# A change to a kernel

A Trainium2 kernel in raw Bass. Each change is traced through the code before it is run; then its result is given, and at the end why.

## The inputs

The reference program's inputs, by name, type and shape:

~~~text
x: float32 [3125, 256]
src: int32 [50000]
dst: int32 [50000]
edge_weight: float32 [50000]
L0_gnn_W_static: float32 [3, 64, 64]
L0_gnn_b_static: float32 [3, 64]
L0_gnn_W1: float32 [256, 128]
L0_gnn_b1: float32 [128]
L0_gnn_W2: float32 [128, 64]
L0_gnn_b2: float32 [64]
L0_gnn_W_aggr: float32 [256, 256]
L0_gnn_b_aggr: float32 [256]
L0_ffn_gate_w: float32 [256, 8]
L0_ffn_gate_b: float32 [8]
L0_ffn_w1: float32 [8, 256, 1024]
L0_ffn_b1: float32 [8, 1024]
L0_ffn_w2: float32 [8, 1024, 256]
L0_ffn_b2: float32 [8, 256]
L1_gnn_W1: float32 [256, 256]
L1_gnn_b1: float32 [256]
L1_gnn_W2: float32 [256, 256]
L1_gnn_b2: float32 [256]
L1_gnn_gamma: float32 [256]
L1_gnn_beta: float32 [256]
L1_ffn_gamma: float32 [256]
L1_ffn_beta: float32 [256]
L1_ffn_Wr: float32 [256, 8]
L1_ffn_br: float32 [8]
L1_ffn_W1: float32 [8, 256, 512]
L1_ffn_b1: float32 [8, 512]
L1_ffn_W2: float32 [8, 512, 256]
L1_ffn_b2: float32 [8, 256]
~~~

## The kernel

This version passes the check below. Parts that the changes do not touch are left out, as marked.

~~~python
from contextlib import ExitStack, contextmanager
import concourse.bass as bass
from concourse import mybir
F32 = mybir.dt.float32
BF16 = mybir.dt.bfloat16
F16 = mybir.dt.float16
I32 = mybir.dt.int32
U32 = mybir.dt.uint32
ALU = mybir.AluOpType
ACT = mybir.ActivationFunctionType
AX = mybir.AxisListType
N, D, E = 3125, 256, 50000
P = 125
T = N // P
NB = T * T
EC = E // P
C0 = 64
# ... lines 18 to 35 left out
    def sem(name):
        sems.append(nc.alloc_semaphore(name=unique(name)))
        return sems[-1]
# ... lines 39 to 44 left out
J = 18
# ... lines 46 to 58 left out
def sort_edges(nc, g):
    ROWS, B = E // P, 4
    Q = ROWS // B
# ... lines 62 to 65 left out
    with stage(nc) as (ctx, sem):
        sb = lambda n, s, d: ctx.enter_context(nc.sbuf_tensor(unique(n), s, d))
        bank = [ctx.enter_context(nc.psum_tensor(unique(f"bank_a{k}"), [128, 512], F32)) for k in range(8)]
        ids_i, w = sb("ids_i", [Q, 2, B * P], I32), sb("w_a", [Q, B * P], F32)
        ids, part = sb("ids", [Q, 2, B * P], F32), sb("part_a", [Q, 2, B * P], F32)
# ... lines 71 to 85 left out
        x, stats, small = g.x_in, sb("stats0", [P, T, 6], F32), sb("small0", [P, 4, T], F32)
        rest = sb("left0", [P, T, C0], F32)
        HID, BOTH, CHUNK = 128, D + C0, 5
# ... lines 89 to 91 left out
        skip, both = sb("skip_a", [P, 2 * CHUNK, D], F32), sb("both_a", [P, 2, T, C0], F32)
# ... lines 93 to 98 left out
        bucket_read, hot_ready, based = sem("bucket_read"), sem("hot_ready_a"), sem("based")
        pair_ready, pair_used = sem("pair_ready"), sem("pair_used")
        placed_ready, placed_sum = sem("placed_ready"), sem("placed_sum")
        rows_done, var_ready, rstd_ready, scale_ready = (sem(k) for k in ("rows_done0", "var_ready0", "rstd_ready0", "scale_ready0"))
        cleared, nn_in = sem("cleared_a"), sem("nn_in")
# ... lines 104 to 106 left out
        normal, part_ready, rest_ready = sem("normal"), sem("part_ready0"), sem("rest_ready0")
# ... lines 108 to 118 left out
        with nc.Block() as block:
            @block.sync
            def _(sp):
# ... lines 122 to 128 left out
                sp.wait_ge(cleared, 1)
                sp.dma_start(low[C0:128, 0:D], g.L0_gnn_W_aggr[C0:128, :]).then_inc(nn_in, 16)
                sp.dma_start(low[0:C0, D:BOTH], g.L0_gnn_W_static[0]).then_inc(nn_in, 16)
                for m in range(T // CHUNK):
                    sp.wait_ge(nn_out_read, (m + 1) * CHUNK)
                    r = m % 2 * CHUNK
                    move(sp, g.skip[:, m * CHUNK:(m + 1) * CHUNK, :], skip[:, r:r + CHUNK, :], skip_out[m % 2])
# ... lines 136 to 140 left out
            def _(pool):
                G = nc.gpsimd
                for out, pattern, base, by_lane in ((limits, [[P, T]], 0, 0), (nth_row, [[1, J]], 0, 0),
                                                    (row_no, [[1, B]], 0, B), (tile_no, [[1, T]], 1, 0)):
                    G.iota(out[:], pattern=pattern, base=base, channel_multiplier=by_lane,
                           allow_small_or_imprecise_dtypes=True).then_inc(consts, 1)
                G.memset(low[:], 0.0).then_inc(cleared, 1)
                G.memset(ones16[:], 1.0).then_inc(ones_set, 1)
                pool.wait_ge(ones_set, 1)
                G.affine_select(out=tri[:], in_=ones16[0:P, 0:P], compare_op=ALU.is_gt, fill=0.0, base=0,
                                pattern=[[1, P]], channel_multiplier=-1).then_inc(consts, 1)
# ... lines 152 to 162 stand in the diff
                A = nc.scalar
                act.dma_start(ids_i[:, 0, :], by_row(g.src)).then_inc(src_in, 16)
                weights = row_field[:].rearrange("q f b e -> q f (b e)")[:, W0:W0 + 3, :]
                act.wait_ge(w_in, 16)
                A.copy(weights[:, 0], w[:]).then_inc(weight_part, 1)
                for k in range(1, 3):
                    act.wait_ge(weight_left, k)
                    A.copy(weights[:, k], left[:]).then_inc(weight_part, 1)
                for n, f in enumerate((SRC, DST, W0, W0 + 1, W0 + 2)):
                    act.wait_ge(selected, n + 3)
                    A.copy(field[:, :, :, f, :], per_tile(f)[:, :, :, None].to_broadcast([P, J, T, 2])).then_inc(field_ready, 1)
                root(nc, act, small[:, 1, :], small[:, 3, :], var_ready, rstd_ready)
                act.wait_ge(scale_ready, 1)
# ... lines 176 to 191 stand in the diff
                    for t in range(t0, t0 + k):
                        act.wait_ge(nn_out, t + 1)
                        if t >= 2 * CHUNK:
                            act.wait_ge(skip_out[t // CHUNK % 2], t // (2 * CHUNK) * 32)
                        A.copy(skip[:, t % (2 * CHUNK), :], bank[7][0:P, 0:D])
                        A.copy(both[:, :, t, :], bank[7][0:P, D:D + 2 * C0].rearrange("p (a c) -> p a c", a=2)
                               ).then_inc(nn_out_read, 1)
                act.wait_ge(pair_used, J)
                for b in range(4, 7):
                    keep_slots(A.copy, b)
            @block.tensor
            def _(pe):
# ... lines 204 to 226 left out
                mm.then_inc(based, 1)
                def turn_two(q):
                    t0, k = TWOS[q]
                    pe.wait_ge(normal, t0 + k)
# ... lines 231 to 254 left out
                def beside(n):
# ... lines 256 to 258 left out
                    elif k == 1:
                        hidden_two(q)
# ... lines 261 to 267 stand in the diff
                for j in range(J):
                    pe.wait_ge(pair_ready, 2 * j + 2)
                    for d in range(T):
                        slot = (j - FROM) * (T // STRETCH) + d // STRETCH
                        while d % STRETCH == 0 and begun < pieces and begun * slots < pieces * (slot + 1):
                            beside(begun)
                            begun += 1
# ... lines 275 to 284 left out
            def _(dve):
# ... lines 286 to 297 left out
                V.tensor_scalar_add(part[:], part[:], ROUND).then_inc(dve_step, 1)
# ... lines 299 to 304 left out
                tiles = row_field[:, SRC_TILE:SRC_TILE + 2].rearrange("q f b e -> q f (b e)")
                V.tensor_scalar(tiles, part[:], -ROUND, 1.0, ALU.add, ALU.add).then_inc(tiles_ready, 1)
                dve.wait_ge(weight_part, 1)
                weights = row_field[:].rearrange("q f b e -> q f (b e)")[:, W0:W0 + 3, :]
                V.tensor_tensor(left[:], w[:], weights[:, 0], ALU.subtract).then_inc(weight_left, 1)
# ... lines 310 to 314 left out
                V.tensor_tensor(left[:], left[:], weights[:, 1], ALU.subtract).then_inc(weight_left, 1)
# ... lines 316 to 327 left out
                for t in range(T):
                    V.bn_stats(stats[:, t, :], x[:, t, :]).then_inc(rows_done, 1)
                dve.wait_ge(rows_done, T)
# ... lines 331 to 337 left out
                V.scalar_tensor_tensor(out=var, in0=var, scalar=1.0 / D, in1=dif, op0=ALU.mult,
                                       op1=ALU.add).then_inc(var_ready, 1)
                dve.wait_ge(hot_ready, J // SIX)
# ... lines 341 to 348 left out
                dve.wait_ge(based, 1)
# ... lines 350 to 375 left out
                for j in range(1, J):
                    rank_of(j)
                    if j >= 2:
# ... lines 379 to 384 stand in the diff
                dve.wait_ge(pair_used, J)
                for b in range(4):
# ... lines 387 to 402 left out
def rank_edges(nc, g):
    G = 16
# ... lines 405 to 407 left out
    with stage(nc) as (ctx, sem):
# ... lines 409 to 414 left out
        ones_nb, before, rest = (scratch([P, P], BF16) for _ in range(3))
        hot, junk = scratch([P, G, 2, HB], BF16), scratch([P, 2, 2, HB], BF16)
        rank = scratch([P, G], F32)
        most, one = scratch([P, 1], F32), scratch([1, 2], F32)
# ... lines 419 to 424 left out
        with nc.Block() as block:
            @block.sync
            def _(sp):
                sp.dma_start(src_i, g.src.rearrange("(p t) -> p t", p=P)).then_inc(edges_in, 16)
                sp.dma_start(dst_i, g.dst.rearrange("(p t) -> p t", p=P)).then_inc(edges_in, 16)
                sp.dma_start(tmp, g.edge_weight.rearrange("(p t) -> p t", p=P)).then_inc(edges_in, 16)
                sp.wait_ge(ranked, 1)
                sp.dma_start(g.edge_rec, rec.rearrange("p t k -> p (t k)")).then_inc(edges_out, 16)
                sp.dma_start(g.edge_key, keyp).then_inc(edges_out, 16)
                sp.dma_start(g.edge_rank, ranks).then_inc(edges_out, 16)
                sp.wait_ge(edges_out, 48)
            @block.gpsimd
            def _(pool):
                pool.iota(iota_nb, pattern=[[HB, 2], [1, HB]], base=0, channel_multiplier=0,
                          allow_small_or_imprecise_dtypes=True).then_inc(consts, 1)
                pool.memset(ones_nb, 1.0).then_inc(ones_set, 1)
                pool.wait_ge(ones_set, 1)
                pool.affine_select(out=before, in_=ones_nb, compare_op=ALU.is_gt, fill=0.0, base=0,
                                   pattern=[[1, P]], channel_multiplier=-1).then_inc(consts, 1)
                pool.affine_select(out=rest, in_=ones_nb, compare_op=ALU.is_ge, fill=0.0, base=0,
                                   pattern=[[-1, P]], channel_multiplier=1).then_inc(consts, 1)
            @block.scalar
            def _(act):
                act.wait_ge(edges_in, 48)
                nc.scalar.copy(rec[:, :, 0], tmp).then_inc(w_placed, 1)
            @block.vector
            def _(dve):
# ... lines 452 to 480 left out
                def keep(i, h, first):
                    dve.wait_ge(rank_read, i * G + W * h + W)
                    V.tensor_copy(ranks[:, bass.ds(i * G + W * h, W)], rank[:, W * h:W * h + W]).then_inc(ranks_kept, 1)
                    dve.wait_ge(ranks_kept, i * (G // W) + h + 1)
# ... lines 485 to 497 left out
                dve.sem_inc(ranked)
# ... lines 499 to 537 left out
            def _(dve):
                nc.vector.memset(zero[:], 0.0).then_inc(zeroed, 1)
                nc.vector.memset(g.room[:], 0.0)
                nc.vector.memset(g.xr[:], 0.0)
                nc.vector.memset(g.deg[:], 0.0)
                nc.vector.memset(g.dyn[:], 0.0)
            @block.sync
            def _(sp):
                sp.wait_ge(zeroed, 1)
                for t in range(T):
                    for c in range(N // NB):
                        at = slice(t * P, (t + 1) * P), slice(c * NB, (c + 1) * NB)
                        sp.dma_start(g.weights[at[0], at[1]], zero[:]).then_inc(stored, 16)
                        sp.dma_start(g.high[at[0], at[1]], zero16[:, 0:NB]).then_inc(stored, 16)
                sp.wait_ge(stored, 2 * 16 * T * (N // NB))
# ... lines 553 to 560 left out
def inverse_root(nc, dve, step, value, rooted, tmp, done):
    dve.wait_ge(done, 1)
    step(nc.vector.reciprocal(tmp, rooted))
    step(nc.vector.tensor_tensor(tmp, tmp, value, ALU.mult))
    step(nc.vector.tensor_tensor(tmp, tmp, rooted, ALU.add))
# ... lines 566 to 579 stand in the diff
    step(V.tensor_tensor(var, stats[:, :, 2], stats[:, :, 5], ALU.add))
    step(V.tensor_scalar_mul(mean, mean, 0.5))
    step(V.tensor_tensor(dif, dif, dif, ALU.mult))
    step(V.tensor_scalar(dif, dif, 0.25, EPS, ALU.mult, ALU.add))
    V.scalar_tensor_tensor(out=var, in0=var, scalar=1.0 / D, in1=dif, op0=ALU.mult, op1=ALU.add).then_inc(var_ready, 1)
    inverse_root(nc, dve, step, var, mean2, dif, rstd_ready)
    with dve.Fori(0, T // FEW) as m:
        for u in range(FEW):
            t = m * FEW + u
            if scale is None:
                V.tensor_scalar(one(xn, t), one(x, t), mean[:, bass.ds(t, 1)], var[:, bass.ds(t, 1)], ALU.subtract,
                                ALU.mult).then_inc(rows_done, 1)
            else:
                V.scalar_tensor_tensor(out=one(xn, t), in0=one(x, t), scalar=mean[:, bass.ds(t, 1)], in1=scale,
                                       op0=ALU.subtract, op1=ALU.mult).then_inc(halfway, 1)
        if scale is not None:
            for u in range(FEW):
                t = m * FEW + u
                dve.wait_ge(halfway, t + 1)
                V.scalar_tensor_tensor(out=one(xn, t), in0=one(xn, t), scalar=var[:, bass.ds(t, 1)], in1=shift,
                                       op0=ALU.mult, op1=ALU.add).then_inc(rows_done, 1)
    dve.wait_ge(rows_done, 2 * T)
# ... lines 602 to 607 left out
def load_slots(nc, g):
    CH = NB // P
    with stage(nc) as (ctx, sem):
        sb = lambda n, s, d: ctx.enter_context(nc.sbuf_tensor(unique(n), s, d))
        raw = sb("raw_slots", [P, CH, P, 2], F32)
        turned = [ctx.enter_context(nc.psum_tensor(unique(f"turned{k}"), [P, 2, 512], F32)) for k in range(2)]
# ... lines 614 to 616 left out
        whole = g.h[:].rearrange("p t c -> p (t c)")[:, 0:NB]
# ... lines 618 to 620 left out
            def _(sp):
                sp.dma_start(raw[:].rearrange("q c e k -> q c (e k)"),
                             g.slots.rearrange("(c q e) k -> q c (e k)", c=CH, q=P)).then_inc(slots_in, 16)
            @block.tensor
            def _(pe):
                pe.wait_ge(slots_in, 16)
                for k in range(2):
                    for c in range(CH):
                        out = turned[k][:, c // 4, (c % 4) * P:(c % 4 + 1) * P]
                        nc.tensor.transpose(out, raw[:, c, :, k], g.ident[0:P, 0:P]).then_inc(turned_done, 1)
            @block.vector
            def _(dve):
                step = Step(dve, dve_step)
                dve.wait_ge(turned_done, 2 * CH)
                for c, (lo, hi) in enumerate(((0, 4 * P), (4 * P, NB))):
                    step(nc.vector.tensor_copy(whole[:, lo:hi], turned[0][:, c, 0:hi - lo]))
                    step(nc.vector.tensor_copy(code[:, lo:hi], turned[1][:, c, 0:hi - lo]))
                step(nc.vector.tensor_scalar(field[:, 0, :], code[:], 7, None, ALU.logical_shift_right))
                step(nc.vector.tensor_scalar(field[:, 1, :], code[:], 127, None, ALU.bitwise_and))
                step(nc.vector.tensor_scalar_add(g.slot_ids[:], field[:], 1.0))
                step(nc.vector.memset(g.slot_deg[:, :, 3:4], 1.0))
                split3(nc, step, whole, lambda k: g.slot_deg[:, :, k], left[:])
def build_blocks(nc, g):
    R = 2
    C = P + 1
    with stage(nc) as (ctx, sem):
        sb = lambda n, s, d: ctx.enter_context(nc.sbuf_tensor(unique(n), s, d))
# ... lines 648 to 657 left out
        hot_ready, weighted = sem("hot_ready_b"), sem("weighted")
# ... lines 659 to 707 left out
            def _(pool):
                def row(s, v, i, first):
                    for j in range(NG):
                        n, r, k = s * NG + j, (v * NG + j) % R, GROUPS[j]
                        if not (first and j < R):
                            pool.wait_ge(blocks, n - R + 1)
                        nc.gpsimd.tensor_copy(degs[:, r, 0:k, :], marks(s, j)[:, 4 * k:12 * k].rearrange(
                            "p (f u z) -> p u f z", f=4, z=2)[:, :, :, 0]).then_inc(degs_ready, 1)
                rows(pool, row)
# ... lines 717 to 734 left out
            def _(sp):
                def row(s, v, i, first):
                    for j in range(NG):
                        n, r, k, lo = s * NG + j, (v * NG + j) % R, GROUPS[j], BASES[j] * P
                        sp.wait_ge(ev_w, n + 1)
                        for p0, p1 in PARTS:
                            sp.dma_start(g.weights[bass.ds(s * P + p0, p1 - p0), lo:lo + k * P],
                                         strip[p0:p1, r, 0:k, :].rearrange("p u e -> p (u e)")).then_inc(strip_out[r], 16)
                rows(sp, row)
                for r in range(R):
                    sp.wait_ge(strip_out[r], (T * NG + 1 - r) // R * 32)
# ... lines 746 to 798 left out
def turn_tiles(nc, pe, rows, width, psum, ident, wait_free, turned, rows_done=None, before=0,
               then=None):
# ... lines 801 to 817 left out
def static_messages(nc, g):
    CHUNK = 5
    with stage(nc) as (ctx, sem):
        sb = lambda n, s, d: ctx.enter_context(nc.sbuf_tensor(unique(n), s, d))
# ... lines 822 to 824 left out
        deg_ready, root_done, dve_step = sem("deg_ready"), sem("root_done_s"), sem("dve_step_s")
        scaled_ready, part_ready, left_ready, own_done = sem("scaled_ready_s"), sem("part_ready_s"), sem("left_ready_s"), sem("own_done")
        NM = T // CHUNK
# ... lines 828 to 830 left out
        with nc.Block() as block:
            @block.sync
            def _(sp):
                move(sp, scaled, g.both[:, 0], product_in)
                sp.dma_start(g.b_static[:], g.L0_gnn_b_static[None, :, :].to_broadcast([P, 3, C0])).then_inc(rest_in, 16)
                sp.dma_start(g.w_static[:], g.L0_gnn_W_static.rearrange("k i o -> i k o")).then_inc(rest_in, 16)
                sp.dma_start(g.b2[:], g.L0_gnn_b2[None, :].to_broadcast([P, C0])).then_inc(rest_in, 16)
                move(sp, g.h, g.both[:, 1], rest_in)
                sp.wait_ge(rest_in, 80)
            @block.scalar
            def _(act):
                root(nc, act, g.dinv_s[:], rooted[:], deg_ready, root_done)
                def part(m, k):
                    if k == 0:
                        act.wait_ge(scaled_ready, m + 1)
                    else:
                        act.wait_ge(left_ready, lefts.index((m, k)) + 1)
                    nc.scalar.copy(g.parts[0][:, at(m), k, :], scaled[:, at(m), :]).then_inc(part_ready, 1)
                for m, k in order:
                    part(m, k)
            @block.vector
            def _(dve):
# ... lines 853 to 857 left out
                def start(m):
                    whole, own, dinv = scaled[:, at(m), :], g.own[:, at(m), :], g.dinv_s[:, at(m), None].to_broadcast(shape)
                    V.tensor_tensor(whole, whole, dinv, ALU.mult).then_inc(scaled_ready, 1)
                    dve.wait_ge(scaled_ready, m + 1)
                    V.tensor_tensor(own, whole, dinv, ALU.mult).then_inc(own_done, 1)
                def subtract(m, k):
                    dve.wait_ge(part_ready, order.index((m, k - 1)) + 1)
                    dve.wait_ge(own_done, m + 1)
                    V.tensor_tensor(scaled[:, at(m), :], scaled[:, at(m), :], g.parts[0][:, at(m), k - 1, :],
                                    ALU.subtract).then_inc(left_ready, 1)
# ... lines 868 to 873 left out
                dve.wait_ge(own_done, NM)
                V.tensor_tensor(g.own[:], g.own[:], g.b_static[:, 0:1, :].to_broadcast([P, T, C0]),
                                ALU.add).then_inc(own_done, 1)
                dve.wait_ge(own_done, NM + 1)
def clear_rows(nc, pool, zero, out, cleared, done):
    nc.gpsimd.memset(zero[:], 0.0).then_inc(cleared, 1)
    pool.wait_ge(cleared, 1)
# ... lines 881 to 888 left out
def static_sums(nc, g, i):
    now, after = g.parts[i % 2], g.parts[(i + 1) % 2]
    with stage(nc) as (ctx, sem):
        sb = lambda n, s, d: ctx.enter_context(nc.sbuf_tensor(unique(n), s, d))
# ... lines 893 to 896 left out
        aggregated, agg_read, before_relu, h_ready = sem("aggregated"), sem("agg_read"), sem("before_relu"), sem("h_ready")
        h_turned, turn_read, multiplied = sem("h_turned_s"), sem("turn_read_s"), sem("multiplied_s")
# ... lines 899 to 904 stand in the diff
            for d in range(T + 3):
                body(d, d % 2)
        within = lambda n: 0 <= n < T
        again = lambda n: n >= 2
# ... lines 909 to 919 stand in the diff
            def _(pe):
# ... lines 921 to 948 left out
            def _(act):
# ... lines 950 to 955 left out
                def take_turned(n, b):
# ... lines 957 to 959 left out
                    nc.scalar.copy(hT[:, b, :], p_turn[b][0:C0, 0:P]).then_inc(turn_read, 1)
# ... lines 961 to 967 left out
            def _(dve):
# ... lines 969 to 981 left out
                def split(n, b):
                    whole, c = scaled[:, b, :], [0]
# ... lines 984 to 988 left out
                    split3(nc, step, whole, lambda k: after[:, n, k, :], left[:])
                    V.scalar_tensor_tensor(out=g.own[:, n, :], in0=whole, scalar=g.dinv_s[:, n:n + 1],
                                           in1=g.b_static[:, i + 1, :], op0=ALU.mult, op1=ALU.add).then_inc(split_step, 1)
                def body(d, b):
                    if within(d):
# ... lines 994 to 1001 stand in the diff
    xr, skip = g.xr, g.room[:, 0:2 * T * D].bitcast(F32).rearrange("p (t c) -> p t c", t=T)
    with stage(nc) as (ctx, sem):
        sb = lambda n, s, d: ctx.enter_context(nc.sbuf_tensor(unique(n), s, d))
        ps = lambda n, k: [ctx.enter_context(nc.psum_tensor(unique(f"{n}{b}"), [128, 512], F32)) for b in range(k)]
        summed, hT = sb("summed_l", [P, 2, 2, C0], F32), sb("hT_l", [C0, 2, P], F32)
        wa, ba = sb("wa_l", [C0, D], F32), sb("ba_l", [P, D], F32)
        p_agg, p_turn, p_out = ps("p_agg_l", 2), ps("p_turn_l", 2), ps("p_out_l", RING)
        aggregated, agg_read, before_relu, h_ready = sem("aggregated_l"), sem("agg_read_l"), sem("before_relu_l"), sem("h_ready_l")
        turned, turn_read, out_done, out_read = sem("turned_l"), sem("turn_read_l"), sem("out_done_l"), sem("out_read_l")
# ... lines 1011 to 1017 stand in the diff
        tiles = lambda k: range(begun(k - 1), begun(k))
        with nc.Block() as block:
            @block.sync
            def _(sp):
                sp.dma_start(wa[:], g.L0_gnn_W_aggr[0:C0, :]).then_inc(wa_in, 16)
                sp.dma_start(ba[:], g.L0_gnn_b_aggr[None, :].to_broadcast([P, D])).then_inc(ba_in, 16)
                sp.wait_ge(aggregated, FIRST)
                for c in range(NM):
                    move(sp, xr[:, part(c), :], g.x.rearrange("(t p) d -> p t d", p=P)[:, part(c), :], x_in[c])
# ... lines 1027 to 1039 stand in the diff
                    pe.wait_ge(h_ready, q + 1)
                    if q >= 2:
                        pe.wait_ge(turn_read, q - 1)
                    nc.tensor.transpose(p_turn[q % 2][0:C0, 0:P], row(g.h, q), g.ident[0:P, 0:P]).then_inc(turned, 1)
                def multiply(q):
                    pe.wait_ge(turn_read, q + 1)
                    if q >= RING:
                        pe.wait_ge(out_read, q - RING + 1)
# ... lines 1048 to 1055 left out
                for k in range(T):
# ... lines 1057 to 1063 left out
                    if k == 0:
                        pe.wait_ge(wa_in, 16)
                    if begun(k) > begun(k - 1):
                        turn_and_multiply(begun(k - 1), begun(k))
                turn_and_multiply(begun(T - 1), T)
            @block.scalar
            def _(act):
                for q in range(T):
                    act.wait_ge(turned, q + 1)
                    if q >= 2:
                        act.wait_ge(out_done, q - 1)
                    nc.scalar.copy(hT[:, q % 2, :], p_turn[q % 2][0:C0, 0:P]).then_inc(turn_read, 1)
            @block.vector
            def _(dve):
                V = nc.vector
                def update(k, b):
# ... lines 1080 to 1083 left out
                    V.scalar_tensor_tensor(out=summed[:, b, 1, :], in0=summed[:, b, 0, :], scalar=g.dinv_s[:, k:k + 1],
                                           in1=row(g.own, k), op0=ALU.mult, op1=ALU.add).then_inc(before_relu, 1)
# ... lines 1086 to 1091 stand in the diff
                    V.tensor_tensor(xr[:, part(c), :], xr[:, part(c), :], skip[:, part(c), :], ALU.add).then_inc(based, 1)
                def add(q):
                    dve.wait_ge(based, q // FEW + 1)
# ... lines 1095 to 1114 stand in the diff
        rec, keyp, rank = sb("rec_x", [P, EC, 2], F32), sb("keyp_x", [P, EC], F32), sb("rank_x", [P, EC], F32)
        low, at = sb("low_x", [P, EC], F32), sb("at_x", [P, EC], U32)
# ... lines 1117 to 1120 left out
        with nc.Block() as block:
            @block.sync
            def _(sp):
                sp.dma_start(rec[:].rearrange("p t k -> p (t k)"), g.edge_rec).then_inc(edges_in, 16)
                sp.dma_start(keyp[:], g.edge_key).then_inc(edges_in, 16)
                sp.dma_start(rank[:], g.edge_rank).then_inc(edges_in, 16)
                sp.wait_ge(blanked, 2)
                sp.dma_start(g.slots.rearrange("(p n) k -> p (n k)", p=P),
                             blank[:].rearrange("p n k -> p (n k)")).then_inc(blank_out, 16)
# ... lines 1130 to 1152 left out
            def _(pool):
                bound = pool.to_reg(NB * P - 1)
                pool.wait_ge(blank_out, 16)
                with pool.Fori(0, EC // 4) as i:
                    pool.wait_ge(four_ready, i + 1)
                    pool.sem_inc(go)
# ... lines 1159 to 1166 left out
        sb = lambda n, s, d: ctx.enter_context(nc.sbuf_tensor(unique(n), s, d))
# ... lines 1168 to 1240 left out
            def _(pe):
                def body(s, d, n, counts, begin):
                    pe.wait_ge(hot, n + 1)
                    nc.tensor.matmul(p_w[:, 0:P], src32[:], dst32[:], start=True, stop=True)
                    nc.tensor.matmul(p_c[:, 0:P], src16[:], dst16[:], start=True, stop=True)
                    nc.tensor.matmul(p_t[:, 0:P], dst16[:], src16[:], start=True, stop=True)
                    nc.tensor.matmul(p_deg[:, 0:4], dst16[:], degs[:], start=True, stop=True).then_inc(product, 1)
                    pe.wait_ge(turned_ready, n + 1)
                    nc.tensor.matmul(p_dyn[:, 0:3 * C0], turned[:], xrow[:], start=True, stop=True).then_inc(dyn_done, 1)
                buckets(pe, body)
# ... lines 1251 to 1262 left out
def add_high_counts(nc, g, i):
    rounds = nc.values_load(g.rounds[0:1, 0:1], min_val=1, max_val=2)
    with nc.If(rounds > 1):
        nc.all_engine_barrier()
        with stage(nc) as (ctx, sem):
            high = ctx.enter_context(nc.sbuf_tensor(unique("high_y"), [P, P], BF16))
            part = ctx.enter_context(nc.sbuf_tensor(unique("part_y"), [P, 3 * C0], BF16))
# ... lines 1270 to 1276 left out
            with nc.Block() as block:
                @block.sync
                def _(sp):
                    def body(s, d, n):
                        sp.dma_start(high[:], g.high[bass.ds(s * P, P), bass.ds(d * P, P)]).then_inc(read, 16)
                        sp.wait_ge(used, n + 1)
                        sp.sem_inc(held)
                    blocks(sp, body)
                @block.tensor
                def _(pe):
                    def body(s, d, n):
                        pe.wait_ge(read, (n + 1) * 16)
                        pe.wait_ge(taken, n + 1)
                        nc.tensor.matmul(total[:, 0:3 * C0], high[:], part[:], start=True, stop=True).then_inc(summed, 1)
                    blocks(pe, body)
                @block.vector
                def _(dve):
                    V = nc.vector
                    def body(s, d, n):
# ... lines 1296 to 1306 left out
                        dve.sem_inc(used)
# ... lines 1308 to 1315 left out
def route_first(nc, g, ahead_in):
    with stage(nc) as (ctx, sem):
        sb = lambda n, s, d: ctx.enter_context(nc.sbuf_tensor(unique(n), s, d))
        ps = lambda n: ctx.enter_context(nc.psum_tensor(unique(n), [128, 512], F32))
        xn, xT = sb("xn_r", [P, T, D], F32), sb("xT_r", [128, F, N], F32)
        C, PARTS_OF = P + 1, 5
        lane, tile = sb("lane_r", [P, T, 2], BF16), sb("tile_r", [P, T, 2], BF16)
        lane_hot, tile_hot = sb("lane_hot_r", [P, T, C], BF16), sb("tile_hot_r", [P, PARTS_OF, T, SLOTS], BF16)
        which, number16 = sb("which_r", [P, T, 2], BF16), sb("number16_r", [P, SLOTS], BF16)
# ... lines 1325 to 1331 stand in the diff
        logits, a, b = sb("logits_r", [P, T, NE], F32), sb("a_r", [P, T, NE], F32), sb("b_r", [P, T, NE], F32)
        hot, totals = sb("hot_r", [P, T, NE], F32), sb("totals_r", [P, 2, T, NE], F32)
# ... lines 1334 to 1339 left out
        rows_done, var_ready, root_done = sem("rows_done_r"), sem("var_ready_r"), sem("root_done_r")
# ... lines 1341 to 1344 left out
        with nc.Block() as block:
            @block.sync
            def _(sp):
# ... lines 1348 to 1355 left out
                for m in range(T // 5):
                    now = slice(m * 5, (m + 1) * 5)
                    sp.wait_ge(rows_done, T + 5 * (m + 1))
# ... lines 1359 to 1375 left out
            def _(act):
                root(nc, act, small[:, 1, :], small[:, 3, :], var_ready, root_done)
                def take_gate(q):
                    t0, k = QUADS[q]
                    act.wait_ge(gate_done, q + 1)
                    nc.scalar.copy(by_gate[:, t0 * P:(t0 + k) * P], p_by_gate[0:NE, 0:k * P]).then_inc(gate_read, 1)
                n = 0
                for q, (t0, k) in enumerate(QUADS):
                    for f in range(F):
                        act.wait_ge(turned, n + 1)
                        nc.scalar.copy(xT[:, f, t0 * P:(t0 + k) * P], psum[n % 4][:, 0:k * P]).then_inc(turn_read, 1)
# ... lines 1387 to 1393 left out
            def _(pe):
# ... lines 1395 to 1413 left out
                turn_tiles(nc, pe, xn, D, psum, g.ident, turn_read, turned, rows_done, T, gate_quad)
# ... lines 1415 to 1424 left out
                mm.then_inc(listed, 1)
            @block.vector
# ... lines 1427 to 1433 stand in the diff
                V = nc.vector
                step(V.tensor_tensor(logits[:], p_gate[0:P, 0:T * NE].rearrange("p (t e) -> p t e", e=NE),
                                     gate_b[:, None, :].to_broadcast([P, T, NE]), ALU.add))
                step(V.tensor_reduce(top[:], logits[:], AX.X, ALU.max))
                V.tensor_tensor(a[:], logits[:], bc(top), ALU.subtract).then_inc(exp_asked, 1)
# ... lines 1439 to 1442 left out
                dve.sem_inc(hot_ready)
# ... lines 1444 to 1448 left out
                step(V.tensor_tensor(left[:], total[:], shares[:, 0, :, 0], ALU.subtract))
# ... lines 1450 to 1498 left out
def first_experts(nc, g, ahead_in):
    M1 = F1 // 128
    with stage(nc) as (ctx, sem):
        sb = lambda n, s, d: ctx.enter_context(nc.sbuf_tensor(unique(n), s, d))
# ... lines 1503 to 1505 left out
        w1, w2, b2, b1_rows = g.w1_first, g.w2_first, g.b2_first, g.b1_rows1
# ... lines 1507 to 1519 left out
        out_done, out_read = sem("out_done_f"), sem("out_read_f")
# ... lines 1521 to 1523 left out
            def _(sp):
                for e in range(2, NE):
                    k = e % 2
                    sp.wait_ge(hid_done, (e - 1) * M1)
                    sp.dma_start(w1[:, k], g.L0_ffn_w1[e].rearrange("(f i) o -> i f o", i=128)).then_inc(w_in[k], 16)
                    sp.wait_ge(out_done, (e - 1) * CT)
                    sp.dma_start(w2[:, k], g.L0_ffn_w2[e].rearrange("(m i) o -> i m o", i=128)).then_inc(w_in[k], 16)
# ... lines 1531 to 1652 left out
def second_gnn(nc, g):
    RING = 5
    FEW = 5
    BATCHES = [(0, 5), (5, T)]
    CHUNKS = [(t, min(4, T - t)) for t in range(0, T, 4)]
# ... lines 1658 to 1660 left out
    with stage(nc) as (ctx, sem):
        sb = lambda n, s, d: ctx.enter_context(nc.sbuf_tensor(unique(n), s, d))
        xn, later = sb("xn_w", [P, T, D], F32), sb("later_w", [P, T, D], F32)
# ... lines 1664 to 1670 left out
        stats, small = sb("stats_w", [P, T, 6], F32), sb("small_w", [P, 6, T], F32)
# ... lines 1672 to 1681 left out
        dve_step, x_added, rows_done = sem("dve_step_w"), sem("x_added_w"), sem("rows_done_w")
        deg_ready, deg_rooted, var_ready, root_done = (sem(k) for k in ("deg_ready", "deg_rooted", "var_ready_w", "root_done_w"))
# ... lines 1684 to 1698 left out
        whole = lambda c: slice(CHUNKS[c][0] * P, (CHUNKS[c][0] + CHUNKS[c][1]) * P)
        wide = lambda c: CHUNKS[c][1] * P
        with nc.Block() as block:
# ... lines 1702 to 1714 left out
            def _(pool):
                for o, (i, chunks) in enumerate(ORDER):
                    for s in range(T):
                        if within(chunks, s):
                            n = nth(o, s)
                            own = strips[:, n % RING, (s - chunks[0][0]) * P:(s - chunks[0][0] + 1) * P]
                            pool.wait_ge(strip_in[n % RING], turn(n))
                            nc.gpsimd.tensor_tensor(own, own, g.ident[0:P, 0:P], ALU.add).then_inc(looped, 1)
            @block.scalar
            def _(act):
                A = nc.scalar
# ... lines 1726 to 1845 left out
            def _(dve):
# ... lines 1847 to 1856 left out
                for n, (lo, hi) in enumerate(BATCHES):
# ... lines 1858 to 1865 left out
                    mean, var, dif, mean2, base, both = (small[:, k, lo:hi] for k in range(6))
# ... lines 1867 to 1965 left out
def route_second(nc, g, w_all_in):
    with stage(nc) as (ctx, sem):
        sb = lambda n, s, d: ctx.enter_context(nc.sbuf_tensor(unique(n), s, d))
        ps = lambda n: ctx.enter_context(nc.psum_tensor(unique(n), [128, 512], F32))
        xn, xT = sb("xn_z", [P, T, D], F32), sb("xT_z", [128, F, N], F32)
# ... lines 1971 to 1978 left out
        part, rest = sb("part_z", [P, 2, T], F32), sb("rest_z", [P, 2, T], F32)
        stats, small = sb("stats_z", [P, T, 6], F32), sb("small_z", [P, 4, T], F32)
# ... lines 1981 to 1989 left out
        tiles, ends, starts = (sb(f"{k}_z", [P, NE], F32) for k in ("tiles", "ends", "starts"))
# ... lines 1991 to 1994 left out
        rows_done, var_ready, root_done = sem("rows_done_z"), sem("var_ready_z"), sem("root_done_z")
# ... lines 1996 to 1998 left out
        xn_out, halfway = sem("xn_out_z"), sem("halfway")
# ... lines 2000 to 2166 left out
        sb = lambda n, s, d: ctx.enter_context(nc.sbuf_tensor(unique(n), s, d))
# ... lines 2168 to 2181 left out
            def _(sp):
                sp.dma_start(b1_rows[:], g.L1_ffn_b1.rearrange("e (m i) -> (e m) i", i=128)).then_inc(b1_in, 16)
# ... lines 2184 to 2306 left out
def combine_second(nc, g):
    FEW = 5
    with stage(nc) as (ctx, sem):
        y = ctx.enter_context(nc.sbuf_tensor(unique("y_u"), [P, 2, T, D], F32))
        loaded = [sem(f"loaded_u{m}") for m in range(T // FEW)]
        first_added, summed, x_out = sem("first_added"), sem("summed_u"), sem("x_out_u")
        by_tile = lambda a: a.rearrange("(t p) d -> p t d", p=P)
        with nc.Block() as block:
            @block.sync
            def _(sp):
                for m in range(T // FEW):
                    now = slice(m * FEW, (m + 1) * FEW)
                    for k in range(2):
                        move(sp, y[:, k, now, :], by_tile(g.results2[k * N:(k + 1) * N, :])[:, now, :], loaded[m])
            @block.vector
            def _(dve):
                for t in range(T):
                    dve.wait_ge(loaded[t // FEW], 64)
                    for k in range(2):
                        if k:
                            dve.wait_ge(first_added, t + 1)
                        nc.vector.scalar_tensor_tensor(
                            out=g.xr[:, t, :], in0=y[:, k, t, :], scalar=g.shares[:, k, t:t + 1], in1=g.xr[:, t, :],
                            op0=ALU.mult, op1=ALU.add).then_inc(summed if k else first_added, 1)
            @block.scalar
            def _(act):
                for m in range(T // FEW):
                    now = slice(m * FEW, (m + 1) * FEW)
                    act.wait_ge(summed, (m + 1) * FEW)
                    move(act, by_tile(g.out)[:, now, :], g.xr[:, now, :], x_out)
                act.wait_ge(x_out, T // FEW * 32)
def second_ffn(nc, g):
    with ExitStack() as ctx:
        sb = lambda n, s, d: ctx.enter_context(nc.sbuf_tensor(unique(n), s, d))
# ... lines 2341 to 2348 left out
            def _(pe):
                pe.wait_ge(w_all_in, NE * 32)
# ... lines 2351 to 2359 left out
            def _(pool):
                pool.iota(g.iota[:], pattern=[[1, 128]], base=1, channel_multiplier=0,
                          allow_small_or_imprecise_dtypes=True).then_inc(ready, 1)
                pool.memset(g.ones[:], 1.0).then_inc(ones_ready, 1)
                pool.wait_ge(ones_ready, 1)
                pool.affine_select(out=g.ident[:], in_=g.ones[:], compare_op=ALU.is_equal, fill=0.0, base=0,
                                   pattern=[[-1, 128]], channel_multiplier=1).then_inc(ready, 1)
                pool.wait_ge(ready, 2)
def program(nc, g):
    dram = lambda n, s: nc.dram_tensor(n, s, F32).ap()
    g.slots = dram("slots", (NB * P, 2))
    g.xn, g.weights, g.dinv = dram("xn_dram", (N, D)), dram("weights_dram", (N, N)), dram("dinv_dram", (N,))
    g.edge_rec, g.edge_key, g.edge_rank = dram("edge_rec", (P, 2 * EC)), dram("edge_key", (P, EC)), dram("edge_rank", (P, EC))
    g.high = nc.dram_tensor("high_counts", (N, N), BF16).ap()
    g.skip, g.both = dram("skip_dram", (P, T, D)), dram("both_dram", (P, 2, T, C0))
    g.results = dram("results_dram", (N, D))
    g.results2 = dram("results2_dram", (2 * N, D))
    with ExitStack() as whole:
        keep = lambda ctx, n, s, d: ctx.enter_context(nc.sbuf_tensor(unique(n), s, d))
        g.spare = keep(whole, "spare", [128, 4], F32)
        g.ident, g.ones = keep(whole, "ident", [128, 128], F32), keep(whole, "ones", [128, 128], F32)
        g.iota = keep(whole, "iota", [128, 128], BF16)
        g.rounds, g.all_rounds = keep(whole, "rounds", [1, 1], I32), keep(whole, "all_rounds", [1, 1], I32)
# ... lines 2383 to 2388 stand in the diff
            with ExitStack() as build:
                g.marks = keep(build, "marks", [P, NB * FOLD], BF16)
                scratch = Scratch(g.marks)
                g.slot_ids, g.slot_deg = scratch([P, 2, NB], F32), scratch([P, NB, 4], BF16)
                with ExitStack() as ctx:
                    g.x_in = keep(ctx, "x_in", [P, T, D], F32)
                    sort_edges(nc, g)
                g.xr = whole.enter_context(nc.sbuf_tensor(unique("xr"), [P, T, D], F32, side="right"))
                g.room = graph.enter_context(nc.sbuf_tensor(unique("counts"), [P, (T - FIRST) * N + 3], BF16, side="right"))
                g.first_counts = g.xr[:].rearrange("p t c -> p (t c)").bitcast(BF16)[:, 0:FIRST * N].rearrange(
# ... lines 2399 to 2402 left out
            g.parts, g.own = (g.xparts, keep(graph, "parts", [P, T, 3, C0], BF16)), keep(graph, "own", [P, T, C0], F32)
            g.w_static, g.b_static = keep(graph, "w_static", [C0, 3, C0], F32), keep(graph, "b_static", [P, 3, C0], F32)
            g.dinv_s, g.b2 = keep(graph, "dinv_s", [P, T], F32), keep(graph, "b2", [P, C0], F32)
# ... lines 2406 to 2445 left out
~~~

## The check

Each version is built for the chip and then run in the instruction-level simulator with its race detector on. The run must end, and the outputs must be finite and agree with the reference within bounds. A version can fail by a data race, a semaphore race, a deadlock, NaN or inf, wrong values, a read of memory that it has not written, or a refusal by the build. The simulator fills memory that was never written with NaN and refuses most reads of bytes that still belong to an earlier tile.

## Change 1, to the kernel above

~~~diff
--- before.py
+++ after.py
@@ -152,11 +152,6 @@
                 marks = g.marks[:].rearrange("p (s m) -> p s m", s=T)
                 for b, k in enumerate(GROUPS):
                     G.memset(marks[:, :, BASES[b] * FOLD + 2 * FIELDS * k:(BASES[b] + k) * FOLD], 1.0).then_inc(ones_marked, 1)
-                pool.wait_ge(part_ready, 1)
-                G.tensor_tensor(rest[:], x[:, :, 0:C0], g.xparts[:, :, 0, :], ALU.subtract).then_inc(rest_ready, 1)
-                pool.wait_ge(part_ready, 2)
-                pool.wait_ge(rest_ready, 1)
-                G.tensor_tensor(rest[:], rest[:], g.xparts[:, :, 1, :], ALU.subtract).then_inc(rest_ready, 1)
                 pool.wait_ge(ones_marked, NG)
             @block.scalar
             def _(act):
@@ -176,16 +171,16 @@
                 for t in range(T):
                     A.activation(x[:, t, :], x[:, t, :], ACT.Identity, bias=small[:, 1, t:t + 1],
                                  scale=small[:, 3, t:t + 1]).then_inc(normal, 1)
-                act.wait_ge(normal, T)
-                A.copy(g.xparts[:, :, 0, :], x[:, :, 0:C0]).then_inc(part_ready, 1)
                 act.wait_ge(nn_in, 96)
                 for q, (t0, k) in enumerate(TWOS):
                     act.wait_ge(nn_turned, q + 1)
                     A.copy(xT[:, q % 2, 0:k].rearrange("i u f e -> i (u f e)"),
                            bank[7][:, 0:k * F * P]).then_inc(nn_turn_read, 1)
-                    if q in (2, 4):
-                        act.wait_ge(rest_ready, q // 2)
-                        A.copy(g.xparts[:, :, q // 2, :], rest[:]).then_inc(part_ready, 1)
+                    if q == 1:
+                        A.copy(g.xparts[:, :, 0, :], x[:, :, 0:C0]).then_inc(part_ready, 1)
+                    if q in (4, 7):
+                        act.wait_ge(rest_ready, q // 3)
+                        A.copy(g.xparts[:, :, q // 3, :], rest[:]).then_inc(part_ready, 1)
                     act.wait_ge(nn_hid, q + 1)
                     A.activation(hid[:, q % 2, 0:k].rearrange("i u e -> i (u e)"), bank[7][:, D:D + k * P], ACT.Gelu,
                                  bias=b1[:, 0:1]).then_inc(nn_gelu, 1)
@@ -261,7 +256,7 @@
                     else:
                         out_one(q, k - 2)
                 STRETCH = 5
-                FROM, TILL = 3, J - 1
+                FROM, TILL = 2, J
                 slots, pieces = (TILL - FROM) * T // STRETCH, 2 * len(TWOS) + T
                 pe.wait_ge(nn_in, 96)
                 begun = 0
@@ -379,6 +374,13 @@
                         dve.wait_ge(pair_used, j - 1)
                     value_of(j)
                     place_of(j)
+                    if j == 6:
+                        dve.wait_ge(part_ready, 1)
+                        V.tensor_tensor(rest[:], x[:, :, 0:C0], g.xparts[:, :, 0, :], ALU.subtract).then_inc(rest_ready, 1)
+                    if j == 10:
+                        dve.wait_ge(part_ready, 2)
+                        dve.wait_ge(rest_ready, 1)
+                        V.tensor_tensor(rest[:], rest[:], g.xparts[:, :, 1, :], ALU.subtract).then_inc(rest_ready, 1)
                 step(V.scalar_tensor_tensor(out=counts[:], in0=rank[:], scalar=float(CAPACITY), in1=valid[:],
                                             op0=ALU.is_lt, op1=ALU.mult))
                 V.tensor_reduce(placed[:], counts[:], AX.XY, ALU.add).then_inc(placed_ready, 1)
@@ -566,14 +568,17 @@
     step(nc.vector.tensor_scalar_mul(tmp, tmp, 0.5))
     step(nc.vector.reciprocal(value, tmp))
 def layer_norm(nc, dve, step, x, xn, stats, small, rows_done, var_ready, rstd_ready, scale=None, shift=None,
-               halfway=None):
+               halfway=None, measured=False):
     V = nc.vector
     one = lambda a, t: a[:, bass.ds(t, 1), :].rearrange("p a k -> p (a k)")
     FEW = 5
-    with dve.Fori(0, T // FEW) as m:
-        for u in range(FEW):
-            V.bn_stats(one(stats, m * FEW + u), one(x, m * FEW + u)).then_inc(rows_done, 1)
-    dve.wait_ge(rows_done, T)
+    if measured:
+        dve.sem_inc(rows_done, T)
+    else:
+        with dve.Fori(0, T // FEW) as m:
+            for u in range(FEW):
+                V.bn_stats(one(stats, m * FEW + u), one(x, m * FEW + u)).then_inc(rows_done, 1)
+        dve.wait_ge(rows_done, T)
     mean, var, dif, mean2 = (small[:, k, :] for k in range(4))
     step(V.tensor_tensor(mean, stats[:, :, 1], stats[:, :, 4], ALU.add))
     step(V.tensor_tensor(dif, stats[:, :, 1], stats[:, :, 4], ALU.subtract))
@@ -899,6 +904,7 @@
         scaled_ready, split_step = sem("scaled_ready"), sem("split_step")
         zero = sb("zero_s", [P, 5 * D], F32) if i == 1 else None
         cleared, clear_out = sem("cleared_s"), sem("clear_out_s")
+        weighted = sem("weighted_s")
         SPLIT = 6
         row = lambda a, t: a[:, bass.ds(t, 1), :].rearrange("p a c -> p (a c)")
         def over_tiles(body):
@@ -909,11 +915,6 @@
         with nc.Block() as block:
             @block.gpsimd
             def _(pool):
-                if i == 0:
-                    nc.gpsimd.tensor_tensor(g.h[:], g.h[:], g.b2[:, None, :].to_broadcast([P, T, C0]), ALU.add).then_inc(cleared, 1)
-                    pool.wait_ge(cleared, 1)
-                    nc.gpsimd.tensor_tensor(g.dyn[:], g.dyn[:], g.h[:], ALU.mult).then_inc(cleared, 1)
-                    pool.wait_ge(cleared, 2)
                 if i == 1:
                     clear_rows(nc, pool, zero, g.results.rearrange("n d -> (n d)"), cleared, clear_out)
             @block.tensor
@@ -994,8 +995,14 @@
                         update(d, b)
                     if within(d - 3):
                         split(d - 3, 1 - b)
+                if i == 0:
+                    V.tensor_tensor(g.h[:], g.h[:], g.b2[:, None, :].to_broadcast([P, T, C0]), ALU.add).then_inc(weighted, 1)
+                    dve.wait_ge(weighted, 1)
+                    V.tensor_tensor(g.dyn[:], g.dyn[:], g.h[:], ALU.mult).then_inc(weighted, 1)
                 over_tiles(body)
                 dve.wait_ge(h_ready, T)
+                if i == 0:
+                    dve.wait_ge(weighted, 2)
 def last_sums(nc, g):
     RING, FROM = 4, 16
     now = g.parts[0]
@@ -1011,7 +1018,7 @@
         FEW = 5
         NM = T // FEW
         x_in, skip_in = [sem(f"x_in_l{m}") for m in range(NM)], [sem(f"skip_in_l{m}") for m in range(NM)]
-        wa_in, ba_in, skipped, based = sem("wa_in_l"), sem("ba_in_l"), sem("skipped_l"), sem("based_l")
+        wa_in, ba_in, skipped, based, measured = (sem(k) for k in ("wa_in_l", "ba_in_l", "skipped_l", "based_l", "measured_l"))
         row = lambda a, t: a[:, t, :]
         part = lambda c: slice(FEW * c, FEW * (c + 1))
         begun = lambda k: 0 if k < FROM else min(3 * (k - FROM + 1), k - 1)
@@ -1027,13 +1034,6 @@
                 sp.wait_ge(aggregated, FIRST + 5)
                 for c in range(NM):
                     move(sp, skip[:, part(c), :], g.skip[:, part(c), :], skip_in[c])
-            @block.gpsimd
-            def _(pool):
-                pool.wait_ge(ba_in, 16)
-                for c in range(NM):
-                    pool.wait_ge(skip_in[c], 32)
-                    nc.gpsimd.tensor_tensor(skip[:, part(c), :], skip[:, part(c), :],
-                                            ba[:, None, :].to_broadcast([P, FEW, D]), ALU.add).then_inc(skipped, 1)
             @block.tensor
             def _(pe):
                 def turn(q):
@@ -1086,6 +1086,10 @@
                     dve.wait_ge(before_relu, k + 1)
                     V.scalar_tensor_tensor(out=row(g.h, k), in0=summed[:, b, 1, :], scalar=0.0, in1=row(g.dyn, k),
                                            op0=ALU.max, op1=ALU.add).then_inc(h_ready, 1)
+                def share(c):
+                    dve.wait_ge(skip_in[c], 32)
+                    V.tensor_tensor(skip[:, part(c), :], skip[:, part(c), :], ba[:, None, :].to_broadcast([P, FEW, D]),
+                                    ALU.add).then_inc(skipped, 1)
                 def base(c):
                     dve.wait_ge(x_in[c], 32)
                     dve.wait_ge(skipped, c + 1)
@@ -1095,20 +1099,27 @@
                     dve.wait_ge(out_done, q + 1)
                     V.tensor_tensor(xr[:, q, :], xr[:, q, :], p_out[q % RING][0:P, 0:D],
                                     ALU.add).then_inc(out_read, 1)
+                def measure(q):
+                    dve.wait_ge(out_read, q + 1)
+                    V.bn_stats(g.stats[:, q, :], xr[:, q, :]).then_inc(measured, 1)
+                dve.wait_ge(ba_in, 16)
                 bases = 0
                 for k in range(T):
                     update(k, k % 2)
-                    for q in tiles(k):
-                        while bases * FEW <= q:
-                            base(bases)
-                            bases += 1
+                    if k >= FROM - 1 and (k - FROM + 1) % 2 == 0 and bases < NM:
+                        share(bases)
+                    elif k >= FROM and bases < NM:
+                        base(bases)
+                        bases += 1
+                    for q in tiles(k - 1):
                         add(q)
-                while bases < NM:
-                    base(bases)
-                    bases += 1
-                for q in range(begun(T - 1), T):
+                        if q > 0:
+                            measure(q - 1)
+                for q in range(begun(T - 2), T):
                     add(q)
-                dve.wait_ge(out_read, T)
+                    measure(q - 1)
+                measure(T - 1)
+                dve.wait_ge(measured, T)
 def scatter_again(nc, g):
     with stage(nc) as (ctx, sem):
         sb = lambda n, s, d: ctx.enter_context(nc.sbuf_tensor(unique(n), s, d))
@@ -1325,7 +1336,7 @@
         shares, left = sb("shares_r", [P, 3, T, 2], BF16), sb("left_r", [P, T], F32)
         row_no, free, token = sb("row_no_r", [P, 1], F32), sb("free_r", [P, SLOTS], F32), sb("token_r", [P, SLOTS], F32)
         part, rest = sb("part_r", [P, T], F32), sb("rest_r", [P, T], F32)
-        stats, small = sb("stats_r", [P, T, 6], F32), sb("small_r", [P, 4, T], F32)
+        stats, small = g.stats, sb("small_r", [P, 4, T], F32)
         gate, gate_b = sb("gate_r", [128, F, NE], F32), sb("gate_b_r", [P, NE], F32)
         tri = sb("tri_r", [P, P], F32)
         number, rev = sb("number_r", [P, NE], F32), sb("rev_r", [P, NE], F32)
@@ -1427,7 +1438,7 @@
             def _(dve):
                 step = Step(dve, dve_step)
                 bc = lambda v: v[:, :, None].to_broadcast([P, T, NE])
-                layer_norm(nc, dve, step, g.xr, xn, stats, small, rows_done, var_ready, root_done)
+                layer_norm(nc, dve, step, g.xr, xn, stats, small, rows_done, var_ready, root_done, measured=True)
                 dve.wait_ge(gated, len(QUADS))
                 dve.wait_ge(w_in, 32)
                 dve.wait_ge(consts, 6)
@@ -2383,6 +2394,7 @@
         g.offset = keep(whole, "offset", [P, 1], F32)
         g.deg = keep(whole, "deg", [P, T, 4], F32)
         prepare(nc, g)
+        g.stats = keep(whole, "stats", [P, T, 6], F32)
         g.dyn, g.h = keep(whole, "dyn", [P, T, C0], F32), keep(whole, "h", [P, T, C0], F32)
         with ExitStack() as graph:
             g.xparts = keep(graph, "xparts", [P, T, 3, C0], BF16)
~~~

### Trace

1. Hunks, in the diff's order.
 - Pool in `sort_edges`: two subtractions on `rest` go, with waits on `part_ready` and `rest_ready`.
 - ACT: `act.wait_ge(normal, T)` goes. The copy to `xparts` part 0 moves to `q == 1`, and parts 1 and 2 move to `q in (4, 7)`.
 - PE: `FROM, TILL` becomes 2, 18.
 - DVE: the two subtractions appear at j == 6 and j == 10.
 - `layer_norm`: a `measured` branch with `dve.sem_inc(rows_done, T)`.
 - `static_sums`: the h and dyn work moves from Pool to DVE, on a new semaphore `weighted`.
 - `last_sums`: the Pool addition of `ba` to `skip` becomes DVE `share(c)`. New `measure(q)` writes `g.stats`. The order of share, base, add changes.
 - `route_first`: `stats` is `g.stats`, and `measured=True` is passed.
 - `program`: `g.stats` of [125, 25, 6] F32, 600 bytes per partition.

2. ACT copy at q == 1. It reads `x[:, :, 0:C0]` for all 25 tiles, written in place by 25 ACT activations. Is the read ordered after tiles 4 to 24, now that the wait on `normal` is gone? For `nn_turned` at 2, PE's waits on `normal` give only the tiles that PE turned. However, at q = 0 ACT has already passed `act.wait_ge(nn_hid, q + 1)`. The hidden matmul reads `xT`, which ACT fills in its q = 0 copy carrying `nn_turn_read`, and that copy stands behind all 25 activations. The Trainium skill's PSUM page calls ScalarE's queue strict FIFO, so completion of that copy, seen through PE, covers them. PE's wait on `nn_turn_read` is in omitted lines; without it `xT` would already be raced in the passing code. No printed fault here.

3. Subtractions on DVE. Both operands are SBUF F32 and BF16, legal for VectorE. At j = 6 the wait is `part_ready` 1, and at j = 10 it is `part_ready` 2 and `rest_ready` 1. The second write to `rest` follows ACT's part 1 copy, which raised `part_ready` to 2. ACT waits `q // 3`: 4 gives 1, 7 gives 2. The counts agree.

4. Can j = 6 stall DVE against PE? `slots` = 16 * 25 // 5 = 80. `pieces` = 2 * len(TWOS) + 25, which is 51 if TWOS has 13 pairs. For j = 1, d = 20, slot = -1 and 0 < 0 is false, so nothing begins early. After j = 2 (slot 4) 51 * 5 / 80 = 3.2, so 4 pieces have begun; after j = 6 (slot 24) 16; after j = 10 (slot 44) 29. When DVE stops at j = 6 it has issued `value_of(6)` and `place_of(6)`, so PE can pass its wait for pair 6. Sixteen pieces reach well past q = 1, and 29 pass q = 4 at about four pieces per pair. The exact order of pieces is in omitted lines; the margin is wide.

5. `static_sums` with i == 0. DVE writes `g.h` with `weighted` 1, waits for it, multiplies `g.dyn`, and waits `weighted` 2 at the end. For i == 1 nothing touches `weighted`. The removed Pool block held the only printed access to these buffers in this stage. Closed on printed lines.

6. `layer_norm` with `measured`. `rows_done` jumps by 25, so the later waits from T upward keep their meaning. `g.stats` is filled by `measure` for all 25 tiles under `dve.wait_ge(measured, T)`, and read in a later stage. Each `measure(q)` waits `out_read` q + 1, after `add(q)`.

7. `last_sums`, share and base. RING, FROM = 4, 16; FEW = 5; NM = 5. The test `k >= FROM - 1 and (k - FROM + 1) % 2 == 0` holds for k = 15, 17, 19, 21, 23. By hand: k = 15 share(0); 16 base(0); 17 share(1); 18 base(1); 19 share(2); 20 base(2); 21 share(3); 22 base(3); 23 share(4); 24 base(4). Each base increments `based` once, so it can reach 4 at k = 22, and 5 only at k = 24.

8. `last_sums`, adds. `begun(k) = min(3 * (k - 15), k - 1)` for k >= 16: begun(16) = 3, 17 is 6, 18 is 9, 19 is 12, 20 is 15, 21 is min(18, 20) = 18, 22 is min(21, 21) = 21, 23 is min(24, 22) = 22. `tiles(k - 1)` is range(begun(k - 2), begun(k - 1)). `add(q)` opens with `dve.wait_ge(based, q // FEW + 1)`.
 - k = 17: q 0 to 2, needs 1, has 1.
 - k = 18: q 3 to 5, needs 2, has 2.
 - k = 19: q 6 to 8, needs 2, has 2.
 - k = 20: q 9 to 11, needs 3, has 3.
 - k = 21: q 12 to 14, needs 3, has 3.
 - k = 22: q 15 to 17, needs 4, has 4.
 - k = 23: q 18 to 20. For q = 20 the need is 20 // 5 + 1 = 5, and only 4 bases have been issued.

9. Does anything else raise `based`? The one printed increment is in `base`, on DVE itself. At k = 23 the branch takes `share(4)`, since 23 - 15 = 8 is even, so the `elif` with base is skipped. base(4) stands at k = 24, behind this wait on the same engine. The removed lines held `while bases * FEW <= q: base(bases)`, which issued base(4) before add(20). Without them DVE waits for its own later instruction.

10. Does the hang depend on timing? DVE's stream is in order and `based` cannot exceed 4 before the wait for 5. PE and ACT increment other semaphores, and no schedule frees it. Once DVE stops, `out_read` stays at 20, update(24) never runs, and the stage cannot end.

11. Weighing. The ordering of the ACT copy closes through the PE round trip, and the semaphore counts of the other moves agree. The wait in `add(20)` at k = 23 is certain on every schedule. The forecast is that the version hangs in `last_sums`, with DVE waiting for `based` 5 while it stands at 4.

Verdict before the run: it deadlocks (chance of passing: 3 in 100).

### Result

The version deadlocked.

~~~text
DeadlockException: Deadlock detected!
simulate(): machine quiescent with 5 timeline(s) still parked — deadlock:
  Core 0: DVE waits for an instruction of its own.
  The program has branches, so an instruction said to be still to come may never run.
  Core 0: DVE is stuck at I-10504 (EventSemaphore, just before kernel.py:1100): based_l_1 (Sem121) is 4 and must be >= 5. DVE I-10516 (TensorTensor, kernel.py:1096) would add 1, but comes 7 instructions after this wait, on the same engine.
  Core 0: PL is stuck at I-10553 (EventSemaphore): barrier_Pool_Activation_PE_DVE_SP_gather (Sem96) is 1 and must be >= 4. SP I-10561 (Drain) would add 1, but comes 1 instruction after I-10551, where SP is stuck; 94 more instructions would add to it.
  Core 0: PE is stuck at I-10153 (EventSemaphore, just before kernel.py:1043): h_ready_l_1 (Sem103) is 24 and must be >= 25. DVE I-10513 (TensorScalarPtr, kernel.py:1087) would add 1, but comes 5 instructions after I-10504, where DVE is stuck.
  Core 0: SP is stuck at I-10551 (EventSemaphore, just after kernel.py:58): barrier_Pool_Activation_PE_DVE_SP_release (Sem97) is 0 and must be >= 1. PL I-10554 (EventSemaphore) would add 4, but comes 1 instruction after I-10553, where PL is stuck; 23 more instructions would add to it.
  Core 0: ACT is stuck at I-10234 (EventSemaphore, just before kernel.py:1075): turned_l_1 (Sem104) is 24 and must be >= 25. PE I-10154 (Matmult, kernel.py:1043) would add 1, but comes 1 instruction after I-10153, where PE is stuck.
~~~

## Trying a fix

Steps 8 and 9 found it: `based_l_1` at 4 against 5 is the wait in `add(20)`, and DVE I-10516, 7 instructions later, is `base(4)`. The repair must issue `base(4)` after `share(4)` and before `add(20)`; restoring the removed catch-up loop does that.

~~~diff
--- before.py
+++ after.py
@@ -1113,4 +1113,7 @@
                         bases += 1
                     for q in tiles(k - 1):
+                        while bases * FEW <= q:
+                            base(bases)
+                            bases += 1
                         add(q)
                         if q > 0:
~~~

At k = 23 `share(4)` is issued first, then q = 20 triggers `base(4)`, which raises `based` to 5 before `add(20)`. At k = 24 `bases` is 5, so nothing repeats. Earlier iterations keep their order, and no space or semaphore is added. The remaining risk is a second fault in `measure`, or in `route_first` with its 25-step `sem_inc`, which the first run never reached. Chance of passing: 87 in 100.

The patched version passed the check.

The run confirms that `base(4)` ahead of `add(20)` ends the hang, and that `measured` and the 25-step `sem_inc` then pass; the patched version was not run on a chip. The patch cures the fault and keeps the change's fixed schedule for the other bases. If "which the first run never reached" takes in `measure`, it is false: `measure(18)` stands before `add(20)`. The final adds need no mend.

## Why change 1 failed

The deciding rule, from the code and the message, is that an engine cannot pass a wait when an increment that it still needs can come only from a later instruction of its own stream. Before the change, `while bases * FEW <= q:` placed each base ahead of the add that needed it. A chip would hang too: the Trainium skill's page on debugging hangs names unsatisfiable waits as a cause of hangs.

The trace in hindsight. Steps 7 to 10 decided it, and recounted they hold.

Step 2 rests on a left-out wait on `nn_turn_read`. Step 4 assumes 13 pairs and leaves the order of the pieces to omitted lines. The patched version keeps both places and passed, so the simulator accepts them; that settles nothing about the chip. The trace named no second fault, and the run showed none.

To carry over. When a loop that issued work on demand is replaced by a fixed schedule on one engine, tabulate for each trip the increments issued so far against the value each wait in that trip needs, to the last trip and the waits after the loop.
